# A change to a kernel

A Trainium2 kernel in raw Bass. Each change is traced through the code before it is run; then its result is given, and at the end why.

## The inputs

The reference program's inputs, by name, type and shape:

~~~text
x: float32 [16, 128, 256]
ctx_2048: float32 [16, 128, 256]
L0_attn_Wq: float32 [256, 256]
L0_attn_bq: float32 [256]
L0_attn_Wk: float32 [64, 256]
L0_attn_bk: float32 [64]
L0_attn_Wv: float32 [64, 256]
L0_attn_bv: float32 [64]
L0_attn_Wo: float32 [256, 256]
L0_attn_bo: float32 [256]
L0_attn_q_gain: float32 [16]
L0_xattn_time_decay: float32 [256]
L0_xattn_time_first: float32 [256]
L0_ffn_up_weight: float32 [1024, 256]
L0_ffn_down_weight: float32 [256, 1024]
L0_ffn_up_scale: float32 [1024]
L0_ffn_down_scale: float32 [256]
L0_ffn_output_scale: float32 [1]
~~~

## The kernel

This version passes the check below. Parts that the changes do not touch are left out, as marked.

~~~python
from contextlib import ExitStack
import numpy as np
import concourse.bass as bass
from concourse import mybir
ALU = mybir.AluOpType
ACT = mybir.ActivationFunctionType
F32 = mybir.dt.float32
F16 = mybir.dt.float16
BF16 = mybir.dt.bfloat16
I32 = mybir.dt.int32
AX_X = mybir.AxisListType.X
B, S, D = 16, 128, 256
H, KVH = 16, 4
HD = D // H
KVD = KVH * HD
NQK = H + KVH
QK = NQK * HD
DFF = 1024
T = 2
PAIRS = B // T
NC = D // 128
NJ = DFF // 128
E = D + 2 * KVD
REP = H // KVH
VW = 32
QTR = 32
BR = 96
HB = REP + 1
BLOCKS = T * HB + T
SEG = S + 1
MASKED = -1e30
RMS_EPS = 1.1920929e-07
LN_EPS = 1e-5
GAIN_LIMIT = 16.0
U_MAX = 60.0
U_MIN = -50.0
K_UP = 20.0
def build(nc, x, xT, ctxT, wqkv, biases, gains, wo, decay_in, first_in, up, down, up_s, down_s, out_s,
          rope_cos, rope_sin, ident_in, out):
    with ExitStack() as ctx:
        def sb(name, shape, dt=F32):
            return ctx.enter_context(nc.sbuf_tensor(name, shape, dt))
        def sem(name):
            return ctx.enter_context(nc.semaphore(name))
        banks = ctx.enter_context(nc.psum_tensor("banks", [128, 8, 512], F32))
        HID_N = 2
        XT_N = 4
        X_N = 3
        CTX_N = 2
        V_N = 4
        SQ_N = 1
        RSC_N = 2
        ROPE_N = 1
        ROT_N = 2
        QN_N = 2
        STACK_N = 3
        ROWS_N = 3
        PROBS_N = 3
        ATT_N = 1
        R1_N = 2
        X1_N = 2
        MV_N = 2
        KE_N = 2
        Z_N = 2
        X2_N = 3
        R3_N = 2
        OUT_N = 2
# ... lines 68 to 123 left out
        row_max = sb("row_max", [128, T * KVH, REP])
        shift = sb("shift", [128, S])
        probs = sb("probs", [128, PROBS_N, KVH, REP, S])
        prec = sb("prec", [128, T, H])
        att_un = sb("att_un", [128, T, REP, S])
        att = sb("att", [128, ATT_N, T, H, HD])
        attT_sb = sb("attT_sb", [128, NC, T, 128])
        r1 = sb("r1", [128, R1_N, T, D])
        x1 = sb("x1", [128, X1_N, T, D])
        stats = [sb(f"stats{n}", [128, MV_N, T, 3]) for n in range(3)]
        veps = [sb(f"veps{n}", [128, MV_N, T]) for n in range(3)]
        rstd = [sb(f"rstd{n}", [128, MV_N, T]) for n in range(3)]
        offset = [sb(f"offset{n}", [128, MV_N, T]) for n in range(3)]
        ke = sb("ke", [128, KE_N, NC, 2, T, SEG])
        state = sb("state", [128, 2 * NC * T * SEG + 1])
        ratio = sb("ratio", [128, NC, 2, T, S])
        newt = sb("newt", [128, NC, T, S])
        rec0 = sb("rec0", [128, NC, T, S])
        ny = sb("ny", [128, NC, T, S])
        z = sb("z", [128, Z_N, T, D])
        x2 = sb("x2", [128, X2_N, T, D])
        x2hi = sb("x2hi", [128, NC, T, S], F16)
        x2lo = sb("x2lo", [128, NC, T, S], F16)
        hid = sb("hid", [128, HID_N, 2, T * S])
        hid_hi = sb("hid_hi", [128, NJ, T * S], F16)
        hid_lo = sb("hid_lo", [128, NJ, T * S], F16)
        r3 = sb("r3", [128, R3_N, T, D])
        outb = sb("outb", [128, OUT_N, T, D])
        up_f = sb("up_f", [128, NC, DFF])
        dn_f = sb("dn_f", [128, NJ, D])
        tables = probs[:, 0].rearrange("p g j s -> p (g j s)")
        masked_f = tables[:, 0:4 * REP * QTR].rearrange("p (u j q) -> p u j q", u=4, j=REP)
        maskq_f = tables[:, 1024:1024 + REP * S].rearrange("p (j s) -> p j s", j=REP)
        later_f = probs[:, 1]
        spare = probs[0:BR, 2].rearrange("p g j s -> p (g j s)")
        bias_in = spare[:, 0:E + D]
        bias_rest = spare[:, E + D:2 * (E + D)]
        names = dict(
            qkv_mm=1, scores_mm=8, pv_mm=8, un_tr=2, attT_tr=1, wo_mm=1, x1T_tr=1, ny_tr=1, x2T_tr=1, up_mm=4, dn_mm=4,
            rows_mm=8, rows_max=8, max_tr=1, shift_done=1,
            v_out=1, sq_done=1, ssum_done=1, ln_rms=1, y0_done=1, ysq_done=1, vy_done=1, ny0_done=1,
            rscale_done=1, cos_done=1, sin_done=2, rot_done=1, qn_done=1, hi_done=1, lo_done=1, stack_done=2,
            probs_done=4, un_out=2, prec_done=1, att_done=1, attT_out=1,
            r1_done=1, ag1=1, ve1=1, rs1=1, x1_done=2,
            ek_done=2, kv_done=1, scan_done=1, ratio_done=2, ln_done=1, rec0_done=1, newt_done=1, guess_done=1,
            ny_done=1, z_done=1, ag2=1, ve2=1, rs2=1, x2_done=2,
            x2hi_done=1, x2lo_done=1, hid_done=8, hi0_done=1, hi1_done=1, hi2_done=1, hi3_done=1,
            lo0_done=1, lo1_done=1, lo2_done=1, lo3_done=1,
            o3_done=1, r3_done=1, ag3=1, ve3=1, rs3=1, out_done=2, of1=2, of2=2, of3=2, msq_done=1, vy3_done=1)
        ON = dict(
            qn_done="GGVVGGGV",
            hi_done="AGGGGAGA",
            lo_done="VGVVGGGG",
            stack_done="AVAAAAAA",
            kv_done="VGVVGVGG",
            newt_done="GGGVGGVG",
            guess_done="VVVGGVGV",
            lo2_done="GGGVGGVV",
            r3_done="GGVGVVVV")
        PJ = (0, 2, 4, 0, 2, 0, 6, 2)
        SC = (((2, 6), (2, 4)), ((0, 4), (2, 4)), ((6, 4), (0, 4)), ((2, 4), (6, 4)),
              ((0, 4), (0, 4)), ((4, 2), (2, 4)), ((6, 4), (6, 2)), ((2, 0), (4, 6)))
        PV = ((6, 7), (2, 3), (0, 1), (6, 7), (0, 1), (2, 3), (2, 3), (0, 1))
        AC = (6, 2, 0, 7, 0, 0, 5, 6)
        WO = (6, 2, 1, 6, 4, 4, 3, 3)
        X1 = (3, 6, 6, 6, 4, 2, 6, 5)
        YT = (0, 7, 0, 5, 3, 5, 3, 5)
        X2 = (7, 5, 6, 2, 7, 3, 7, 0)
        DN = (1, 4, 5, 6, 0, 1, 4, 6)
        UP = ((7, 6, 1, 0), (6, 5, 4, 7), (6, 2, 3, 4), (2, 4, 3, 3),
              (7, 2, 0, 1), (4, 7, 5, 6), (4, 7, 5, 6), (7, 5, 1, 7))
        IN_SBUF = ((0, 0, 1, 0), (0, 0, 1, 0), (0, 0, 1, 0), (0, 0, 1, 0),
                   (0, 0, 1, 0), (0, 0, 1, 0), (0, 0, 1, 0), (0, 0, 1, 0))
        LAST_IN_PSUM = (0, 0, 0, 0, 0, 0, 0, 1)
        WHOLE = ()
        FIRST = 2
        first_bank = banks[:, FIRST:FIRST + 2].rearrange("p b f -> p (b f)").bitcast(F16)
        sems = {n: sem(n) for n in names if n not in ON}
        sems.update({n + on: sem(n + on) for n in ON for on in sorted(set(ON[n]))})
        slots = dict(xT_in=XT_N, x_in=X_N, ctx_in=CTX_N, rows_in=ROWS_N, stored=OUT_N)
        moved = {n: [sem(f"{n}{k}") for k in range(slots[n])] for n in slots}
        project_in = [sem(f"project_in{c}") for c in range(NC)]
        first_xT_in = [sem(f"first_xT_in{c}") for c in range(NC)]
        idle_ready = sem("idle_ready")
        ident_half = sem("ident_half")
        first_tr = sem("first_tr")
        first_out = sem("first_out")
        bias_in_done = sem("bias_in_done")
        bias_out_in = sem("bias_out_in")
        bias_out_ready = sem("bias_out_ready")
        gains_in = sem("gains_in")
        rope_in = sem("rope_in")
        params_in = sem("params_in")
        wo_in = sem("wo_in")
        up_in = sem("up_in")
        down_in = sem("down_in")
        ident_done = sem("ident_done")
        bias_ones = sem("bias_ones")
        bias_ready = sem("bias_ready")
        eps_ready = sem("eps_ready")
        value_ready = sem("value_ready")
        masks_made = sem("masks_made")
        masks_ready = sem("masks_ready")
        pads_ready = sem("pads_ready")
        guard_ready = sem("guard_ready")
        gain_ready = sem("gain_ready")
        small_ready = sem("small_ready")
        rates_ready = sem("rates_ready")
        now_ready = sem("now_ready")
        decay_ready = sem("decay_ready")
        up_ready = sem("up_ready")
        dn_signs = sem("dn_signs")
        dn_ready = sem("dn_ready")
        def signal(name, p):
            return sems[name + ON[name][p]] if name in ON else sems[name]
        def done(eng, name, p, k=None):
            k = names[name] if k is None else k
            before = ON[name][:p].count(ON[name][p]) if name in ON else p
            eng.wait_ge(signal(name, p), before * names[name] + k)
        def turn(name, p):
            return p - 1 if name in ("rows_in", "xT_in") else p
        def arrival(name, p):
            return moved[name][turn(name, p) % slots[name]]
        def landed(eng, name, p):
            eng.wait_ge(arrival(name, p), 16 * (turn(name, p) // slots[name] + 1))
        def hidden(p, n):
            if n in WHOLE:
                return hid[:, p % HID_N]
            if IN_SBUF[p][n]:
                return hid[:, sum(IN_SBUF[q][n] for q in range(p)) % HID_N]
            return banks[:, UP[p][n]].rearrange("p (j s) -> p j s", j=2)
        def down_of(j):
            return dn_f[:, j] if j // 2 in WHOLE else dn_sb[:, j]
        def scaled(p):
            return banks[:, DN[p]].rearrange("p (t d) -> p t d", t=T) if LAST_IN_PSUM[p] else r3[:, p % R3_N]
        def alone(eng):
            eng.nop(nofuse=True)
# ... lines 261 to 264 left out
        PARAMS = 16 * len(params)
        ROPE_IN = 16 * len(rope_loads)
        GAINS = 7
        WARM = 8
        SMALL = 6
        MASKS = 8
        GUARDS = 3
# ... lines 272 to 274 left out
            def load_xT(p):
                sp.dma_start(xT_sb[:, p % XT_N], xT[p]).then_inc(arrival("xT_in", p), 16)
            def load_x(p):
                sp.dma_start(x_sb[:, p % X_N], x[p]).then_inc(arrival("x_in", p), 16)
            def load_ctx(p):
                sp.dma_start(ctxT_sb[:, p % CTX_N], ctxT[p]).then_inc(arrival("ctx_in", p), 16)
            def head_rows(p):
                done(sp, "stack_done", p)
                sp.dma_start_transpose(rows[:, p % ROWS_N], stack[:, p % STACK_N].rearrange("p b g r d -> p (b g r d)"))\
                    .then_inc(arrival("rows_in", p), 16)
            def store(p):
                done(sp, "out_done", p)
                sp.dma_start(out[p], outb[:, p % OUT_N]).then_inc(arrival("stored", p), 16)
# ... lines 288 to 365 left out
            def first_rows():
                done(pe, "stack_done", 0)
                pe.wait_ge(ident_half, 1)
                for b in range(BLOCKS):
                    mm = nc.tensor.transpose(first_bank[:, b * 128:(b + 1) * 128],
                                             stack[:, 0, b].rearrange("p g r d -> p (g r d)"), id_h[:])
                mm.then_inc(first_tr, 1)
            def rows_there(p):
                if p == 0:
                    pe.wait_ge(first_out, 2)
                else:
                    landed(pe, "rows_in", p)
# ... lines 378 to 422 left out
            def products(p, t):
                done(pe, "probs_done", p, 2 * (t + 1))
                if t == 0:
                    done(pe, "v_out", p)
                    if p == 0:
                        pe.wait_ge(value_ready, 1)
                for g in range(KVH):
                    r = VW * g
                    nc.tensor.matmul(banks[r:r + VW, PV[p][t], :], v_sb[:, p % V_N, t, g, :],
                                     probs[:, (T * p + t) % PROBS_N, g].rearrange("p j s -> p (j s)"),
                                     start=True, stop=True).then_inc(sems["pv_mm"], 1)
            def attention_to_tokens(p, t):
                done(pe, "un_out", p, t + 1)
                if p == 0 and t == 0:
                    pe.wait_ge(ident_done, 16)
                for j in range(REP):
                    mm = nc.tensor.transpose(banks[:, PV[p][t], j * 128:(j + 1) * 128], att_un[:, t, j, :], id_f[:])
                mm.then_inc(sems["un_tr"], 1)
            def attention_to_channels(p):
                done(pe, "att_done", p)
                a = att[:, p % ATT_N].rearrange("p t h d -> p t (h d)")
                for c in range(NC):
                    for t in range(T):
                        mm = nc.tensor.transpose(banks[:, AC[p], (2 * c + t) * 128:(2 * c + t + 1) * 128],
                                                 a[:, t, c * 128:(c + 1) * 128], id_f[:])
                mm.then_inc(sems["attT_tr"], 1)
            def project_out(p):
                done(pe, "attT_out", p)
                if p == 0:
                    pe.wait_ge(wo_in, 16)
                    pe.wait_ge(bias_out_ready, 4)
                nc.tensor.matmul(banks[:, WO[p]], ones_b[:], bias_rows[:, E:E + D].unsqueeze(1).to_broadcast([BR, T, D]),
                                 start=True, stop=False)
                for t in range(T):
                    for c in range(NC):
                        mm = nc.tensor.matmul(banks[:, WO[p], t * D:(t + 1) * D], attT_sb[:, c, t, :], wo_sb[:, c, :],
                                              start=False, stop=(t == T - 1 and c == NC - 1))
                mm.then_inc(sems["wo_mm"], 1)
            def x1_to_channels(p):
                done(pe, "x1_done", p)
                for c in range(NC):
                    for t in range(T):
                        mm = nc.tensor.transpose(banks[:, X1[p], (2 * c + t) * 128:(2 * c + t + 1) * 128],
                                                 x1[:, p % X1_N, t, c * 128:(c + 1) * 128], id_f[:])
                mm.then_inc(sems["x1T_tr"], 1)
            def mixed_to_tokens(p):
                done(pe, "ny_done", p)
                for t in range(T):
                    for c in range(NC):
                        mm = nc.tensor.transpose(banks[:, YT[p], t * D + c * 128:t * D + (c + 1) * 128], ny[:, c, t, :],
                                                 id_f[:])
                mm.then_inc(sems["ny_tr"], 1)
            def x2_to_channels(p):
                done(pe, "x2_done", p)
                for c in range(NC):
                    for t in range(T):
                        mm = nc.tensor.transpose(banks[:, X2[p], (2 * c + t) * 128:(2 * c + t + 1) * 128],
                                                 x2[:, p % X2_N, t, c * 128:(c + 1) * 128], id_f[:])
                mm.then_inc(sems["x2T_tr"], 1)
# ... lines 482 to 782 left out
        def _(act):
# ... lines 784 to 789 left out
            def masks():
                act.wait_ge(masks_made, 2)
                for u in range(4):
                    r = QTR * u
                    nc.scalar.activation(masked[r:r + QTR], masked_f[r:r + QTR, u], ACT.Copy).then_inc(masks_ready, 1)
                    nc.scalar.activation(later[r:r + QTR], later_f[r:r + QTR, u], ACT.Copy).then_inc(masks_ready, 1)
            def decay_rates():
                act.wait_ge(params_in, PARAMS)
                nc.scalar.activation(tdec2[:], tdec[:], ACT.Exp).then_inc(rates_ready, 1)
                act.wait_ge(rates_ready, 1)
                nc.scalar.activation(tdec[:], tdec2[:], ACT.Exp, scale=-1.0).then_inc(rates_ready, 1)
            def now_gains():
                act.wait_ge(small_ready, SMALL)
                nc.scalar.activation(now_gain[:], u_clip[:], ACT.Exp).then_inc(now_ready, 1)
            def up_signs():
                act.wait_ge(up_in, 16)
                nc.scalar.activation(up_sb[:], up_f[:], ACT.Sign).then_inc(up_ready, 1)
            def down_signs():
                act.wait_ge(down_in, 16)
                nc.scalar.activation(dn_f[:], dn_f[:], ACT.Sign).then_inc(dn_signs, 1)
            def down_weights():
                act.wait_ge(dn_signs, 1)
                act.wait_ge(small_ready, SMALL)
                for j in range(NJ):
                    nc.scalar.activation(down_of(j), dn_f[:, j], ACT.Copy, scale=ups_pow[:, j:j + 1]).then_inc(dn_ready, 1)
            def squares(p):
                done(act, "qkv_mm", p)
                nc.scalar.activation(sq[:, p % SQ_N].rearrange("p (t h) d -> p t (h d)", t=T), banks[:, PJ[p]:PJ[p] + T, 0:QK],
                                     ACT.Square, scale=HD ** -0.5).then_inc(sems["sq_done"], 1)
            def take_values(p):
                done(act, "qkv_mm", p)
                nc.scalar.activation(v_sb[:, p % V_N, :, :, 0:HD],
                                     banks[:, PJ[p]:PJ[p] + T, QK:E].rearrange("p t (g d) -> p t g d", g=KVH),
                                     ACT.Copy).then_inc(sems["v_out"], 1)
            def mean_log(p):
                done(act, "ssum_done", p)
                if p == 0:
                    act.wait_ge(eps_ready, 3)
                nc.scalar.activation(lnms[:], ssum[:], ACT.Ln, bias=rms_eps[:, 0:1]).then_inc(sems["ln_rms"], 1)
            def first_root(p):
                done(act, "ln_rms", p)
                nc.scalar.activation(y0[:], lnms[:], ACT.Exp, scale=-0.5).then_inc(sems["y0_done"], 1)
            def high_heads(p):
                done(act, "qn_done", p)
                nc.scalar.activation(stack[:, p % STACK_N, 0:T * HB, :, 0, :].rearrange("p b g d -> p (b g) d"),
                                     qn[:, p % QN_N], ACT.Copy).then_inc(signal("hi_done", p), 1)
            def swap_keys(p):
                done(act, "lo_done", p)
                done(act, "hi_done", p)
                k = stack[:, p % STACK_N, 0:T * HB].rearrange("p (t b) g r d -> p t b g r d", t=T)[:, :, REP]
                for to, of in ((0, 1), (1, 0)):
                    nc.scalar.activation(stack[:, p % STACK_N, T * HB:BLOCKS, :, to, :], k[:, :, :, of, :], ACT.Copy)\
                        .then_inc(signal("stack_done", p), 1)
            def first_rows_out():
                act.wait_ge(first_tr, 1)
                half = 8
                nc.scalar.activation(rows[:, 0, 0:half].rearrange("p b s -> p (b s)"), first_bank[:, 0:half * 128], ACT.Copy)\
                    .then_inc(first_out, 1)
            def exps(p, t, h):
                done(act, "scores_mm", p, KVH * (t + 1))
                b = SC[p][t][h]
                nc.scalar.activation(probs[:, (T * p + t) % PROBS_N, 2 * h:2 * h + 2].rearrange("p n j s -> p n (j s)"),
                                     banks[:, b:b + 2], ACT.Exp).then_inc(sems["probs_done"], 1)
            def take_products(p, t):
                done(act, "pv_mm", p, KVH * (t + 1))
                nc.scalar.activation(att_un[:, t].rearrange("p j s -> p (j s)"), banks[:, PV[p][t]], ACT.Copy)\
                    .then_inc(sems["un_out"], 1)
            def take_channels(p):
                done(act, "attT_tr", p)
                nc.scalar.activation(attT_sb[:].rearrange("p c t s -> p (c t s)"), banks[:, AC[p]], ACT.Copy)\
                    .then_inc(sems["attT_out"], 1)
            def keys(p):
                done(act, "x1T_tr", p)
                if p == 0:
                    act.wait_ge(small_ready, SMALL)
                for c in range(NC):
                    nc.scalar.activation(ke[:, p % KE_N, c, 1, :, 0:S], banks[:, X1[p], c * T * S:(c + 1) * T * S]
                                         .rearrange("p (t s) -> p t s", t=T), ACT.Exp, bias=k_bias[:, c:c + 1])\
                        .then_inc(sems["ek_done"], 1)
            def log_den(p):
                done(act, "ratio_done", p)
                nc.scalar.activation(newt[:], ratio[:, :, 1], ACT.Ln).then_inc(sems["ln_done"], 1)
            def first_rec(p):
                done(act, "ln_done", p)
                nc.scalar.activation(rec0[:], newt[:], ACT.Exp, scale=-1.0).then_inc(sems["rec0_done"], 1)
            def high_x2(p):
                done(act, "x2T_tr", p)
                nc.scalar.activation(x2hi[:].rearrange("p c t s -> p (c t s)"), banks[:, X2[p]], ACT.Copy)\
                    .then_inc(sems["x2hi_done"], 1)
            def relu(p, n):
                done(act, "up_mm", p, n + 1)
                if p == 0 and n == 0:
                    act.wait_ge(small_ready, SMALL)
                for s in range(2):
                    j = 2 * n + s
                    nc.scalar.activation(hidden(p, n)[:, s], banks[:, UP[p][n], s * T * S:(s + 1) * T * S],
                                         ACT.Relu, scale=ups_man[:, j:j + 1]).then_inc(sems["hid_done"], 1)
            def high_bits(p, n):
                done(act, "hid_done", p, 2 * n + 2)
                nc.scalar.activation(hid_hi[:, 2 * n:2 * n + 2], hidden(p, n), ACT.Copy)\
                    .then_inc(signal(f"hi{n}_done", p), 1)
            def normed(n, p):
                done(act, f"rs{n + 1}", p)
                done(act, f"of{n + 1}", p)
                rows_of, to, name = ((r1[:, p % R1_N], x1[:, p % X1_N], "x1_done"), (z[:, p % Z_N], x2[:, p % X2_N], "x2_done"),
                                     (r3[:, p % R3_N], outb[:, p % OUT_N], "out_done"))[n]
                for t in range(T):
                    nc.scalar.activation(to[:, t], rows_of[:, t, :], ACT.Identity, bias=offset[n][:, p % MV_N, t:t + 1],
                                         scale=rstd[n][:, p % MV_N, t:t + 1]).then_inc(signal(name, p), 1)
            masks()
            squares(0)
# ... lines 901 to 1115 left out
            high_bits(6, 1)
            done(act, "r3_done", 4)
            normed(1, 7)
            done(act, "lo2_done", 5)
# ... lines 1120 to 1140 left out
        @block.gpsimd
        def _(pool):
            def small_tables():
                nc.gpsimd.memset(half_neg[:], -0.5).then_inc(eps_ready, 1)
                nc.gpsimd.memset(rms_eps[:], RMS_EPS).then_inc(eps_ready, 1)
                nc.gpsimd.memset(zero[:], 0.0).then_inc(eps_ready, 1)
            def value_ones():
                nc.gpsimd.memset(v_sb[:].rearrange("p n t g d -> p (n t g) d")[:, :, HD:VW], 1.0).then_inc(value_ready, 1)
            def mask_tables():
                pool.wait_ge(eps_ready, 3)
                nc.gpsimd.affine_select(out=tables[:, 0:512], in_=zero[:].to_broadcast([128, 512]),
                                        compare_op=ALU.is_ge, fill=pool.to_reg(MASKED),
                                        base=-1, pattern=[[QTR, 4], [0, REP], [1, QTR]], channel_multiplier=-1)\
                    .then_inc(masks_made, 1)
                nc.gpsimd.affine_select(out=later_f.rearrange("p u h s -> p (u h s)"), in_=zero[:].to_broadcast([128, 16 * S]),
                                        compare_op=ALU.is_ge, fill=pool.to_reg(1.0),
                                        base=0, pattern=[[-QTR, 4], [QTR, 4], [-1, S]], channel_multiplier=1)\
                    .then_inc(masks_made, 1)
            def scan_pads():
                nc.gpsimd.memset(ke[:].rearrange("p b c a t s -> p (b c a t) s")[:, :, S:SEG], 0.0).then_inc(pads_ready, 1)
                nc.gpsimd.memset(state[:, 0:1], 0.0).then_inc(pads_ready, 1)
                nc.gpsimd.memset(shift[:], 0.0).then_inc(pads_ready, 1)
            def half_identity():
                pool.wait_ge(ident_done, 16)
                nc.gpsimd.tensor_copy(id_h[:], id_f[:]).then_inc(ident_half, 1)
            def split_out_biases():
                pool.wait_ge(bias_out_in, 16)
                rows_of, rest, to = bias_in[:, E:E + D], bias_rest[:, E:E + D], bias_rows[:, E:E + D]
                nc.gpsimd.tensor_copy(to, rows_of).then_inc(bias_out_ready, 1)
                pool.wait_ge(bias_out_ready, 1)
                nc.gpsimd.tensor_tensor(rest, rows_of, to, ALU.subtract).then_inc(bias_out_ready, 1)
                pool.wait_ge(bias_out_ready, 2)
                nc.gpsimd.tensor_copy(to[0:64], rest[0:64]).then_inc(bias_out_ready, 1)
                pool.wait_ge(bias_out_ready, 3)
                nc.gpsimd.tensor_tensor(to[0:32], rest[0:32], to[0:32], ALU.subtract).then_inc(bias_out_ready, 1)
            def guard_tables():
                pool.wait_ge(pads_ready, 3)
                pool.wait_ge(ident_done, 16)
                nc.gpsimd.affine_select(out=maskq_f.rearrange("p j s -> p (j s)"), in_=zero[:].to_broadcast([128, REP * S]),
                                        compare_op=ALU.is_ge, fill=pool.to_reg(MASKED),
                                        base=0, pattern=[[0, REP], [-1, S]], channel_multiplier=1)\
                    .then_inc(guard_ready, 1)
                nc.gpsimd.tensor_copy(id_b[:], id_f[:]).then_inc(guard_ready, 1)
                pool.wait_ge(guard_ready, 2)
                nc.gpsimd.tensor_copy(maskq_sb[:], maskq_f).then_inc(guard_ready, 1)
            def decays():
                pool.wait_ge(rates_ready, 2)
                for c in range(NC):
                    nc.gpsimd.tensor_copy(dec_sb[:, c].rearrange("p a t s -> p (a t s)"),
                                          tdec[:, c:c + 1].to_broadcast([128, 2 * T * SEG])).then_inc(decay_ready, 1)
                pool.wait_ge(decay_ready, 2)
                nc.gpsimd.memset(dec_sb[:].rearrange("p c a t s -> p (c a t) s")[:, :, S:SEG], 0.0).then_inc(decay_ready, 1)
            def inverse_root(n, p):
                done(pool, f"ag{n + 1}", p)
                if p == 0 and n == 0:
                    pool.wait_ge(eps_ready, 3)
                alone(pool)
                nc.gpsimd.tensor_scalar(veps[n][:, p % MV_N], stats[n][:, p % MV_N, :, 2], 1.0 / D, LN_EPS, ALU.mult, ALU.add)\
                    .then_inc(sems[f"ve{n + 1}"], 1)
            def root(n, p):
                done(pool, f"ve{n + 1}", p)
                nc.gpsimd.tensor_tensor(rstd[n][:, p % MV_N], veps[n][:, p % MV_N], half_neg[:], ALU.pow)\
                    .then_inc(sems[f"rs{n + 1}"], 1)
            def scale_heads(p):
                done(pool, "rscale_done", p)
                done(pool, "rot_done", p)
                nc.gpsimd.tensor_tensor(qn[:, p % QN_N], rot[:, p % ROT_N], rscale[:, p % RSC_N].unsqueeze(2)
                                        .to_broadcast([128, T * NQK, HD]), ALU.mult).then_inc(signal("qn_done", p), 1)
            def high_heads(p):
                done(pool, "qn_done", p)
                nc.gpsimd.tensor_copy(stack[:, p % STACK_N, 0:T * HB, :, 0, :].rearrange("p b g d -> p (b g) d"),
                                      qn[:, p % QN_N]).then_inc(signal("hi_done", p), 1)
            def low_heads(p):
                done(pool, "hi_done", p)
                heads = stack[:, p % STACK_N, 0:T * HB].rearrange("p b g r d -> p (b g) r d")
                nc.gpsimd.tensor_tensor(heads[:, :, 1], qn[:, p % QN_N], heads[:, :, 0], ALU.subtract)\
                    .then_inc(signal("lo_done", p), 1)
            def keys_by_context(p):
                landed(pool, "ctx_in", p)
                done(pool, "ek_done", p)
                k = ke[:, p % KE_N]
                nc.gpsimd.tensor_tensor(k[:, :, 0, :, 0:S], k[:, :, 1, :, 0:S], ctxT_sb[:, p % CTX_N], ALU.mult)\
                    .then_inc(signal("kv_done", p), 1)
            def den_by_rec(p):
                done(pool, "rec0_done", p)
                nc.gpsimd.tensor_tensor(newt[:], ratio[:, :, 1], rec0[:], ALU.mult).then_inc(signal("newt_done", p), 1)
            def num_by_rec(p):
                done(pool, "rec0_done", p)
                nc.gpsimd.tensor_tensor(ratio[:, :, 0], ratio[:, :, 0], rec0[:], ALU.mult).then_inc(signal("guess_done", p), 1)
            def low_bits(p, n):
                done(pool, f"hi{n}_done", p)
                nc.gpsimd.tensor_tensor(hid_lo[:, 2 * n:2 * n + 2], hidden(p, n),
                                        hid_hi[:, 2 * n:2 * n + 2], ALU.subtract).then_inc(signal(f"lo{n}_done", p), 1)
            def add_out(p):
                done(pool, "o3_done", p)
                nc.gpsimd.tensor_tensor(r3[:, p % R3_N], r3[:, p % R3_N], x2[:, p % X2_N], ALU.add)\
                    .then_inc(signal("r3_done", p), 1)
            nc.gpsimd.memset(idle[:], 0.0).then_inc(idle_ready, 1)
            small_tables()
            mask_tables()
            value_ones()
            scan_pads()
            half_identity()
            split_out_biases()
            guard_tables()
            scale_heads(0)
            scale_heads(1)
            high_heads(1)
            low_heads(1)
            high_heads(2)
            high_heads(3)
            scale_heads(4)
            decays()
            inverse_root(0, 0)
            high_heads(4)
            low_heads(4)
            root(0, 0)
            inverse_root(0, 1)
            scale_heads(5)
            root(0, 1)
            low_heads(5)
            den_by_rec(0)
            scale_heads(6)
            inverse_root(0, 2)
            high_heads(6)
            root(0, 2)
            low_heads(6)
            inverse_root(1, 0)
            root(1, 0)
            keys_by_context(1)
            den_by_rec(1)
            low_bits(0, 2)
            low_heads(7)
            inverse_root(0, 3)
            den_by_rec(2)
            inverse_root(1, 1)
            root(1, 1)
            inverse_root(0, 4)
            root(0, 3)
            root(0, 4)
            add_out(0)
            inverse_root(1, 2)
            root(1, 2)
            keys_by_context(4)
            inverse_root(0, 5)
            root(0, 5)
            low_bits(1, 2)
            num_by_rec(3)
            add_out(1)
            den_by_rec(4)
            inverse_root(1, 3)
            num_by_rec(4)
            root(1, 3)
            inverse_root(2, 0)
            inverse_root(2, 1)
            low_bits(2, 2)
            inverse_root(0, 6)
            root(2, 0)
            root(0, 6)
            root(2, 1)
            inverse_root(1, 4)
            den_by_rec(5)
            root(1, 4)
            inverse_root(0, 7)
            root(0, 7)
            inverse_root(2, 2)
            root(2, 2)
            keys_by_context(6)
            inverse_root(1, 5)
            root(1, 5)
            keys_by_context(7)
            num_by_rec(6)
            low_bits(4, 2)
            add_out(3)
            inverse_root(1, 6)
            root(1, 6)
            den_by_rec(7)
            low_bits(5, 2)
            inverse_root(1, 7)
            root(1, 7)
            inverse_root(2, 3)
            root(2, 3)
            inverse_root(2, 4)
            root(2, 4)
            inverse_root(2, 5)
            root(2, 5)
            inverse_root(2, 6)
            root(2, 6)
            inverse_root(2, 7)
            root(2, 7)
        @block.vector
        def _(dve):
            nc.vector.memset(ones_b[:], 0.0).then_inc(bias_ones, 1)
            dve.wait_ge(bias_ones, 1)
            for r in (0, 32, 64):
                nc.vector.memset(ones_b[r:r + 1], 1.0).then_inc(bias_ones, 1)
            def split(a, b, landing, ready):
                dve.wait_ge(landing, 16)
                nc.vector.tensor_copy(bias_rows[:, a:b], bias_in[:, a:b]).then_inc(ready, 1)
                dve.wait_ge(ready, 1)
                nc.vector.tensor_tensor(bias_rest[:, a:b], bias_in[:, a:b], bias_rows[:, a:b], ALU.subtract).then_inc(ready, 1)
                dve.wait_ge(ready, 2)
                nc.vector.tensor_copy(bias_rows[0:64, a:b], bias_rest[0:64, a:b]).then_inc(ready, 1)
                dve.wait_ge(ready, 3)
                nc.vector.tensor_tensor(bias_rows[0:32, a:b], bias_rest[0:32, a:b], bias_rows[0:32, a:b], ALU.subtract)\
                    .then_inc(ready, 1)
            def split_biases():
                split(0, E, bias_in_done, bias_ready)
            def gains_constants():
                nc.vector.memset(gain_b[:], -0.5).then_inc(gain_ready, 1)
                dve.wait_ge(gains_in, 16)
                nc.vector.tensor_tensor(gain_sq[:], gain_in[:], gain_in[:], ALU.mult).then_inc(gain_ready, 1)
                dve.wait_ge(gain_ready, 2)
                nc.vector.tensor_reduce(gain_top[:], gain_sq[:], AX_X, ALU.max).then_inc(gain_ready, 1)
                nc.vector.tensor_scalar(gain_b[:, :, 0:H], gain_in[:].unsqueeze(1).to_broadcast([128, T, H]),
                                        -0.5 * HD ** -0.5, None, ALU.mult).then_inc(gain_ready, 1)
                dve.wait_ge(gain_ready, 4)
                nc.vector.tensor_scalar(small_f[:], gain_top[:], GAIN_LIMIT * GAIN_LIMIT, None, ALU.is_le)\
                    .then_inc(gain_ready, 1)
                dve.wait_ge(gain_ready, 5)
                nc.vector.tensor_scalar(flags[:, 0:1], small_f[:], 0.5, None, ALU.is_gt).then_inc(gain_ready, 1)
                nc.vector.tensor_scalar(flags[:, 1:2], small_f[:], 0.5, None, ALU.is_lt).then_inc(gain_ready, 1)
            def small_constants():
                dve.wait_ge(params_in, PARAMS)
                nc.vector.tensor_scalar(u_clip[:], tfirst[:], U_MAX, U_MIN, ALU.min, ALU.max).then_inc(small_ready, 1)
                nc.vector.tensor_scalar(ups_pow[:].bitcast(I32), ups_sb[:].bitcast(I32), 0x7F800000, None,
                                        ALU.bitwise_and).then_inc(small_ready, 1)
                nc.vector.tensor_scalar(ups_man[:].bitcast(I32), ups_sb[:].bitcast(I32), -0x7F800001, 0x3F800000,
                                        ALU.bitwise_and, ALU.bitwise_or).then_inc(small_ready, 1)
                nc.vector.tensor_scalar(dsc_b[:], dsc_b[:], osc_b[:, 0:1], None, ALU.mult).then_inc(small_ready, 1)
                dve.wait_ge(small_ready, 4)
                nc.vector.tensor_scalar(u_rest[:], u_clip[:], -1.0, K_UP, ALU.mult, ALU.add).then_inc(small_ready, 1)
                dve.wait_ge(small_ready, 5)
                nc.vector.tensor_scalar(k_bias[:], u_rest[:], K_UP, None, ALU.min).then_inc(small_ready, 1)
            def row_maxima(p):
                a = SC[p][0][0]
                for n in range(T * KVH):
                    done(dve, "rows_mm", p, n + 1)
                    nc.vector.tensor_reduce(row_max[:, n], banks[:, a].rearrange("p (j s) -> p j s", j=REP), AX_X,
                                            ALU.max).then_inc(sems["rows_max"], 1)
                done(dve, "max_tr", p)
                nc.vector.tensor_scalar(shift[0:T * H], banks[0:T * H, a + 1, 0:S], -1.0, None, ALU.mult)\
                    .then_inc(sems["shift_done"], 1)
            def head_sums(p):
                done(dve, "sq_done", p)
                nc.vector.tensor_reduce(ssum[:], sq[:, p % SQ_N], AX_X, ALU.add).then_inc(sems["ssum_done"], 1)
            def newton_rms(p):
                done(dve, "y0_done", p)
                if p == 0:
                    dve.wait_ge(gain_ready, GAINS)
                nc.vector.tensor_tensor(ysq[:], y0[:], y0[:], ALU.mult).then_inc(signal("ysq_done", p), 1)
                done(dve, "ysq_done", p)
                nc.vector.scalar_tensor_tensor(vy[:], ssum[:], RMS_EPS, ysq[:], ALU.add, ALU.mult)\
                    .then_inc(signal("vy_done", p), 1)
                done(dve, "vy_done", p)
                nc.vector.scalar_tensor_tensor(ny0[:], vy[:], 3.0, y0[:], ALU.subtract, ALU.mult)\
                    .then_inc(signal("ny0_done", p), 1)
                done(dve, "ny0_done", p)
                nc.vector.tensor_tensor(rscale[:, p % RSC_N], ny0[:], gain_b[:].rearrange("p t h -> p (t h)"), ALU.mult)\
                    .then_inc(signal("rscale_done", p), 1)
            def rope_sines(p):
                done(dve, "qkv_mm", p)
# ... lines 1403 to 1408 left out
                half = HD // 2
                for to, of in ((0, half), (half, 0)):
                    s = sin_sb[:, to:to + half].unsqueeze(1).unsqueeze(1).to_broadcast([128, T, NQK, half])
                    nc.vector.tensor_tensor(to_rows[:, :, :, to:to + half], q[:, :, :, of:of + half], s, ALU.mult)\
                        .then_inc(sems["sin_done"], 1)
            def rope_cosines(p):
                done(dve, "sin_done", p)
                q = banks[:, PJ[p]:PJ[p] + T, 0:QK].rearrange("p t (h d) -> p t h d", d=HD)
                nc.vector.tensor_tensor(q, q, cos_sb[:].unsqueeze(1).unsqueeze(1).to_broadcast([128, T, NQK, HD]), ALU.mult)\
                    .then_inc(sems["cos_done"], 1)
            def rope_sum(p):
                done(dve, "cos_done", p)
                done(dve, "sin_done", p)
                nc.vector.tensor_tensor(rot[:, p % ROT_N].rearrange("p (t h) d -> p t (h d)", t=T),
                                        banks[:, PJ[p]:PJ[p] + T, 0:QK],
                                        rope_b[:, p % ROPE_N].rearrange("p (t h) d -> p t (h d)", t=T), ALU.add)\
                    .then_inc(sems["rot_done"], 1)
            def first_rows_out():
                dve.wait_ge(first_tr, 1)
                half = 8
                nc.vector.tensor_copy(rows[:, 0, half:BLOCKS].rearrange("p b s -> p (b s)"),
                                      first_bank[:, half * 128:BLOCKS * 128]).then_inc(first_out, 1)
            def scale_heads(p):
                done(dve, "rscale_done", p)
                done(dve, "rot_done", p)
                nc.vector.tensor_tensor(qn[:, p % QN_N], rot[:, p % ROT_N], rscale[:, p % RSC_N].unsqueeze(2)
                                        .to_broadcast([128, T * NQK, HD]), ALU.mult).then_inc(signal("qn_done", p), 1)
            def low_heads(p):
                done(dve, "hi_done", p)
                heads = stack[:, p % STACK_N, 0:T * HB].rearrange("p b g r d -> p (b g) r d")
                nc.vector.tensor_tensor(heads[:, :, 1], qn[:, p % QN_N], heads[:, :, 0], ALU.subtract)\
                    .then_inc(signal("lo_done", p), 1)
            def swap_keys(p):
                done(dve, "lo_done", p)
                done(dve, "hi_done", p)
                k = stack[:, p % STACK_N, 0:T * HB].rearrange("p (t b) g r d -> p t b g r d", t=T)[:, :, REP]
                for to, of in ((0, 1), (1, 0)):
                    nc.vector.tensor_copy(stack[:, p % STACK_N, T * HB:BLOCKS, :, to, :], k[:, :, :, of, :])\
                        .then_inc(signal("stack_done", p), 1)
            def attend_norm(p):
                done(dve, "un_tr", p)
                o = banks[:, PV[p][0]:PV[p][0] + T].rearrange("p t (j g d) -> p (t j) g d", j=REP, g=KVH)
                nc.vector.reciprocal(prec[:].rearrange("p t (j g) -> p (t j) g", j=REP), o[:, :, :, HD])\
                    .then_inc(sems["prec_done"], 1)
                done(dve, "prec_done", p)
                nc.vector.tensor_tensor(att[:, p % ATT_N].rearrange("p t (j g) d -> p (t j) g d", j=REP), o[:, :, :, 0:HD],
                                        prec[:].rearrange("p t (j g) -> p (t j) g", j=REP).unsqueeze(3)
                                        .to_broadcast([128, T * REP, KVH, HD]), ALU.mult).then_inc(sems["att_done"], 1)
            def residual(p):
                done(dve, "wo_mm", p)
                landed(dve, "x_in", p)
                nc.vector.tensor_tensor(r1[:, p % R1_N].rearrange("p t d -> p (t d)"), banks[:, WO[p]],
                                        x_sb[:, p % X_N].rearrange("p t d -> p (t d)"), ALU.add).then_inc(sems["r1_done"], 1)
            def moments(n, p):
                done(dve, ("r1_done", "z_done", "r3_done")[n], p)
                rows_of = (r1[:, p % R1_N], z[:, p % Z_N], r3[:, p % R3_N])[n]
                nc.vector.bn_stats(stats[n][:, p % MV_N].rearrange("p t k -> p (t k)"), rows_of.rearrange("p t d -> p d t"))\
                    .then_inc(sems[f"ag{n + 1}"], 1)
            def offsets(n, p):
                done(dve, f"rs{n + 1}", p)
                nc.vector.scalar_tensor_tensor(offset[n][:, p % MV_N], stats[n][:, p % MV_N, :, 1], -1.0, rstd[n][:, p % MV_N],
                                               ALU.mult, ALU.mult).then_inc(signal(f"of{n + 1}", p), T)
            def normed(n, p):
                done(dve, f"rs{n + 1}", p)
                rows_of, to, name = ((r1[:, p % R1_N], x1[:, p % X1_N], "x1_done"), (z[:, p % Z_N], x2[:, p % X2_N], "x2_done"),
                                     (r3[:, p % R3_N], outb[:, p % OUT_N], "out_done"))[n]
                for t in range(T):
                    nc.vector.tensor_scalar(to[:, t], rows_of[:, t, :], stats[n][:, p % MV_N, t, 1:2], rstd[n][:, p % MV_N, t:t + 1],
                                            ALU.subtract, ALU.mult).then_inc(signal(name, p), 1)
            W = NC * T * SEG
            def scan(p):
                done(dve, "kv_done", p)
                if p == 0:
                    dve.wait_ge(decay_ready, 3)
                    dve.wait_ge(pads_ready, 3)
                nc.vector.tensor_tensor_scan(state[:, 1:2 * W + 1], dec_sb[:].rearrange("p c a t s -> p (c a t s)"),
                                             ke[:, p % KE_N].rearrange("p c a t s -> p (c a t s)"), 0.0, ALU.mult, ALU.add)\
                    .then_inc(sems["scan_done"], 1)
            def mix(p):
                done(dve, "scan_done", p)
                if p == 0:
                    dve.wait_ge(now_ready, 1)
                for c in range(NC):
                    nc.vector.scalar_tensor_tensor(
                        ratio[:, c].rearrange("p a t s -> p (a t) s"),
                        ke[:, p % KE_N, c].rearrange("p a t s -> p (a t) s")[:, :, 0:S], now_gain[:, c:c + 1],
                        state[:, 0:2 * W].rearrange("p (c n s) -> p c n s", c=NC, s=SEG)[:, c, :, 0:S],
                        ALU.mult, ALU.add).then_inc(sems["ratio_done"], 1)
            def keys_by_context(p):
                landed(dve, "ctx_in", p)
                done(dve, "ek_done", p)
                k = ke[:, p % KE_N]
                nc.vector.tensor_tensor(k[:, :, 0, :, 0:S], k[:, :, 1, :, 0:S], ctxT_sb[:, p % CTX_N], ALU.mult)\
                    .then_inc(signal("kv_done", p), 1)
            def den_by_rec(p):
                done(dve, "rec0_done", p)
                nc.vector.tensor_tensor(newt[:], ratio[:, :, 1], rec0[:], ALU.mult).then_inc(signal("newt_done", p), 1)
            def num_by_rec(p):
                done(dve, "rec0_done", p)
                nc.vector.tensor_tensor(ratio[:, :, 0], ratio[:, :, 0], rec0[:], ALU.mult).then_inc(signal("guess_done", p), 1)
            def refine(p):
                done(dve, "newt_done", p)
                done(dve, "guess_done", p)
                nc.vector.scalar_tensor_tensor(ny[:], newt[:], 2.0, ratio[:, :, 0], ALU.subtract, ALU.mult)\
                    .then_inc(sems["ny_done"], 1)
            def add_mixed(p):
                done(dve, "ny_tr", p)
                done(dve, "x1_done", p)
                nc.vector.tensor_tensor(z[:, p % Z_N].rearrange("p t d -> p (t d)"), x1[:, p % X1_N].rearrange("p t d -> p (t d)"),
                                        banks[:, YT[p]], ALU.subtract).then_inc(sems["z_done"], 1)
            def low_x2(p):
                done(dve, "x2hi_done", p)
                nc.vector.tensor_tensor(x2lo[:].rearrange("p c t s -> p (c t s)"), banks[:, X2[p]],
                                        x2hi[:].rearrange("p c t s -> p (c t s)"), ALU.subtract)\
                    .then_inc(sems["x2lo_done"], 1)
            def low_bits(p, n):
                done(dve, f"hi{n}_done", p)
                nc.vector.tensor_tensor(hid_lo[:, 2 * n:2 * n + 2], hidden(p, n),
                                        hid_hi[:, 2 * n:2 * n + 2], ALU.subtract).then_inc(signal(f"lo{n}_done", p), 1)
            def scale_out(p):
                done(dve, "dn_mm", p)
                nc.vector.tensor_tensor(scaled(p), banks[:, DN[p]].rearrange("p (t d) -> p t d", t=T),
                                        dsc_b[:].unsqueeze(1).to_broadcast([128, T, D]), ALU.mult)\
                    .then_inc(sems["o3_done"], 1)
            def add_out(p):
                done(dve, "o3_done", p)
                nc.vector.tensor_tensor(r3[:, p % R3_N], scaled(p), x2[:, p % X2_N], ALU.add)\
                    .then_inc(signal("r3_done", p), 1)
            split_biases()
            gains_constants()
# ... lines 1539 to 1725 left out
            done(dve, "ratio_done", 6)
            scan(7)
            low_x2(5)
            low_bits(4, 0)
            den_by_rec(6)
            normed(2, 1)
            refine(6)
            done(dve, "out_done", 1)
            scale_out(3)
            low_bits(4, 1)
            add_mixed(6)
            moments(1, 6)
            mix(7)
            low_bits(4, 3)
            moments(2, 3)
            offsets(1, 6)
            low_bits(5, 0)
            low_bits(5, 1)
            num_by_rec(7)
            refine(7)
            low_x2(6)
            landed(dve, "stored", 0)
            normed(2, 2)
            add_mixed(7)
            done(dve, "out_done", 2)
            scale_out(4)
            moments(1, 7)
            low_bits(5, 3)
            add_out(4)
            offsets(1, 7)
            low_bits(6, 0)
            moments(2, 4)
            landed(dve, "stored", 1)
            normed(2, 3)
            low_bits(6, 1)
            low_x2(7)
            done(dve, "out_done", 3)
            scale_out(5)
            add_out(5)
            low_bits(6, 2)
            low_bits(6, 3)
            moments(2, 5)
            landed(dve, "stored", 2)
            normed(2, 4)
            low_bits(7, 0)
            done(dve, "out_done", 4)
            scale_out(6)
            low_bits(7, 1)
            low_bits(7, 2)
            add_out(6)
            low_bits(7, 3)
            landed(dve, "stored", 3)
            normed(2, 5)
            moments(2, 6)
            scale_out(7)
            done(dve, "out_done", 5)
            add_out(7)
            moments(2, 7)
            landed(dve, "stored", 4)
            normed(2, 6)
            landed(dve, "stored", 5)
            normed(2, 7)
def kernel(x, ctx_2048, L0_attn_Wq, L0_attn_bq, L0_attn_Wk, L0_attn_bk, L0_attn_Wv, L0_attn_bv, L0_attn_Wo,
           L0_attn_bo, L0_attn_q_gain, L0_xattn_time_decay, L0_xattn_time_first, L0_ffn_up_weight,
           L0_ffn_down_weight, L0_ffn_up_scale, L0_ffn_down_scale, L0_ffn_output_scale):
    import concourse.bacc as bacc
    from concourse.bass_utils import run_bass_kernel_spmd
    def a(v):
        return np.asarray(v)
    order = np.arange(H).reshape(KVH, REP).transpose(1, 0).reshape(H)
    wq = a(L0_attn_Wq).reshape(H, HD, D)[order].reshape(D, D)
    bq = a(L0_attn_bq).reshape(H, HD)[order].reshape(D)
    def chunked(w):
        return np.ascontiguousarray(w.reshape(-1, 128, w.shape[1]).transpose(1, 0, 2))
    def to_channels(v):
        return np.ascontiguousarray(a(v).reshape(PAIRS, T, S, NC, 128).transpose(0, 4, 3, 1, 2))
    inv_freq = (np.float32(1.0) / np.float32(10000.0) ** (np.arange(0, HD, 2, dtype=np.float32) / np.float32(HD)))
    freqs = np.outer(np.arange(S, dtype=np.float32), inv_freq.astype(np.float32)).astype(np.float32)
    cos, sin = np.cos(freqs), np.sin(freqs)
    arrays = {
        "x": np.ascontiguousarray(a(x).reshape(PAIRS, T, S, D).transpose(0, 2, 1, 3)),
        "xT": to_channels(x),
        "ctxT": to_channels(ctx_2048),
        "wqkv": chunked(np.concatenate([wq, a(L0_attn_Wk), a(L0_attn_Wv)]).T),
        "biases": np.concatenate([bq, a(L0_attn_bk), a(L0_attn_bv), a(L0_attn_bo)]),
        "gains": a(L0_attn_q_gain)[order],
        "wo": chunked(a(L0_attn_Wo).T.reshape(H, HD, D)[order].reshape(D, D)),
        "decay_in": np.ascontiguousarray(a(L0_xattn_time_decay).reshape(NC, 128).T),
        "first_in": np.ascontiguousarray(a(L0_xattn_time_first).reshape(NC, 128).T),
        "up": chunked(a(L0_ffn_up_weight).T),
        "down": chunked(a(L0_ffn_down_weight).T),
        "up_s": np.ascontiguousarray(a(L0_ffn_up_scale).reshape(NJ, 128).T),
        "down_s": a(L0_ffn_down_scale),
        "out_s": a(L0_ffn_output_scale),
        "rope_cos": np.concatenate([cos, cos], 1).astype(np.float32),
        "rope_sin": np.concatenate([sin, -sin], 1).astype(np.float32),
        "ident_in": np.eye(128, dtype=np.float32),
    }
    nc = bacc.Bacc("TRN2", target_bir_lowering=False, num_devices=1)
    args = [nc.dram_tensor(f"{n}_dram", v.shape, F32, kind="ExternalInput").ap() for n, v in arrays.items()]
    result = nc.dram_tensor("out_dram", (PAIRS, S, T, D), F32, kind="ExternalOutput").ap()
    build(nc, *args, result)
    r = run_bass_kernel_spmd(nc, [{f"{n}_dram": v for n, v in arrays.items()}], core_ids=[0])
    got = r.results[0]["out_dram"]
    return np.ascontiguousarray(got.reshape(PAIRS, S, T, D).transpose(0, 2, 1, 3)).reshape(B, S, D)
~~~

## The check

Each version is built for the chip and then run in the instruction-level simulator with its race detector on. The run must end, and the outputs must be finite and agree with the reference within bounds. A version can fail by a data race, a semaphore race, a deadlock, NaN or inf, wrong values, a read of memory that it has not written, or a refusal by the build. The simulator fills memory that was never written with NaN and refuses most reads of bytes that still belong to an earlier tile.

## Change 1, to the kernel above

~~~diff
--- before.py
+++ after.py
@@ -179,7 +179,8 @@
             newt_done="GGGVGGVG",
             guess_done="VVVGGVGV",
             lo2_done="GGGVGGVV",
-            r3_done="GGVGVVVV")
+            r3_done="GGVGVVVV",
+            ve3="GGGGGGGV")
         PJ = (0, 2, 4, 0, 2, 0, 6, 2)
         SC = (((2, 6), (2, 4)), ((0, 4), (2, 4)), ((6, 4), (0, 4)), ((2, 4), (6, 4)),
               ((0, 4), (0, 4)), ((4, 2), (2, 4)), ((6, 4), (6, 2)), ((2, 0), (4, 6)))
@@ -1196,7 +1197,7 @@
                     pool.wait_ge(eps_ready, 3)
                 alone(pool)
                 nc.gpsimd.tensor_scalar(veps[n][:, p % MV_N], stats[n][:, p % MV_N, :, 2], 1.0 / D, LN_EPS, ALU.mult, ALU.add)\
-                    .then_inc(sems[f"ve{n + 1}"], 1)
+                    .then_inc(signal(f"ve{n + 1}", p), 1)
             def root(n, p):
                 done(pool, f"ve{n + 1}", p)
                 nc.gpsimd.tensor_tensor(rstd[n][:, p % MV_N], veps[n][:, p % MV_N], half_neg[:], ALU.pow)\
@@ -1326,7 +1327,6 @@
             root(2, 5)
             inverse_root(2, 6)
             root(2, 6)
-            inverse_root(2, 7)
             root(2, 7)
         @block.vector
         def _(dve):
@@ -1464,6 +1464,10 @@
                 rows_of = (r1[:, p % R1_N], z[:, p % Z_N], r3[:, p % R3_N])[n]
                 nc.vector.bn_stats(stats[n][:, p % MV_N].rearrange("p t k -> p (t k)"), rows_of.rearrange("p t d -> p d t"))\
                     .then_inc(sems[f"ag{n + 1}"], 1)
+            def variances(n, p):
+                done(dve, f"ag{n + 1}", p)
+                nc.vector.tensor_scalar(veps[n][:, p % MV_N], stats[n][:, p % MV_N, :, 2], 1.0 / D, LN_EPS, ALU.mult, ALU.add)\
+                    .then_inc(signal(f"ve{n + 1}", p), 1)
             def offsets(n, p):
                 done(dve, f"rs{n + 1}", p)
                 nc.vector.scalar_tensor_tensor(offset[n][:, p % MV_N], stats[n][:, p % MV_N, :, 1], -1.0, rstd[n][:, p % MV_N],
@@ -1781,6 +1785,7 @@
             done(dve, "out_done", 5)
             add_out(7)
             moments(2, 7)
+            variances(2, 7)
             landed(dve, "stored", 4)
             normed(2, 6)
             landed(dve, "stored", 5)
~~~

### Trace

1. The diff, hunk by hunk.
 - `ON` gains `ve3="GGGGGGGV"`, so semaphore `ve3` becomes `ve3G` and `ve3V`.
 - `inverse_root` increments `signal(f"ve{n + 1}", p)` in place of `sems[...]`.
 - The GpSimd call `inverse_root(2, 7)` goes; `root(2, 7)` stays.
 - VectorE gains `variances(n, p)`, which reads `stats[n]` slot p % 2, column 2, and writes `veps[n]` slot p % 2.
 - VectorE calls `variances(2, 7)` between `moments(2, 7)` and `landed(dve, "stored", 4)`.

2. Semaphore names. `sems` is built from `names` not in `ON`, then updated with `n + on`, giving `ve3G` and `ve3V`; plain `ve3` no longer exists. The printed users of it are `inverse_root` (through `signal`), `root` (through `done`, which calls `signal`) and `variances`. For n = 0 and 1, `signal("ve1", p)` falls through to `sems["ve1"]`. The string has eight letters, so p = 7 indexes the V. The named semaphores go from 86 to 87; with 14 in `moved` and a few dozen singles, the total stays well below the 256 that the Trainium skill gives per core.

3. Counts on `ve3`.
 - p = 0: `before` is 0, and `root(2, 0)` waits `ve3G >= 1`.
 - p = 3: it waits `ve3G >= 4`.
 - p = 6: it waits `ve3G >= 7`, and seven GpSimd calls, p = 0 to 6, increment it.
 - p = 7: `"GGGGGGG".count("V")` is 0, so it waits `ve3V >= 1`, incremented once by `variances(2, 7)`.

 In the printed order `inverse_root(2, 0)` and `inverse_root(2, 1)` both precede `root(2, 0)`, so could `ve3G >= 1` be met by the p = 1 increment? Both come from one engine with a strict FIFO queue, and that pair is unchanged. `ve3V` has one incrementer, so no different increment can meet its wait.

4. Is the input of `variances(2, 7)` complete? `moments(2, 7)` writes `stats[2][:, 1]` with `.then_inc(sems["ag3"], 1)`. `variances` opens with `done(dve, "ag3", 7)`, that is `ag3 >= 8`, which all eight `moments(2, ...)` must supply. The skill's Vector page warns that back-to-back VectorE instructions do not make a read-after-write safe without a semaphore; this wait supplies one.

5. Who last used the bytes of `veps[2]` slot 1? `inverse_root(2, 5)` wrote them and `root(2, 5)` read them, both on GpSimd. Can VectorE overwrite them while `root(2, 5)` is still reading? `root(2, 5)` increments `rs3` to 6 on completion, and VectorE's `normed(2, 5)` begins with `done(dve, "rs3", 5)`, `rs3 >= 6`, before `moments(2, 6)` and everything after. The sixth increment cannot come from p = 6, because `inverse_root(2, 6)` needs `ag3 >= 7` from a later VectorE instruction. The overwrite is therefore ordered. `inverse_root(2, 6)` and `root(2, 6)`, possibly in flight, touch slot 0, separate bytes.

6. The removed block took with it `done(pool, "ag3", 7)` and a nop. What did that wait protect for `root(2, 7)`? It writes `rstd[2]` slot 1, last read by `normed(2, 5)` on VectorE. The remaining chain is `done(dve, "out_done", 5)` (`>= 12`), `add_out(7)`, `r3_done`, `moments(2, 7)`, `ag3`, `variances`, `ve3V`, then `root(2, 7)`. The `out_done` wait covers completion of `normed(2, 5)`, so the write comes after. `half_neg` was already covered by GpSimd's earlier `eps_ready` wait.

7. Can a cycle form? VectorE waits at `variances` only on its own `moments`. Next `normed(2, 6)` needs `rs3 >= 7` from `root(2, 6)`, whose inputs need `ag3 >= 7`; GpSimd reaches it without needing p = 7. Then `root(2, 7)` needs `ve3V`, already issued on VectorE, and `normed(2, 7)` needs `rs3 >= 8`. The last GpSimd instruction blocks nothing behind it. No cycle.

8. Operands. `tensor_scalar` on VectorE takes an fp32 SBUF input [128, 2] of step 3, two immediates, and an fp32 SBUF output [128, 2]. Only one tensor input exists, so there is no two-quadrant case. The arithmetic is the old formula, `1.0 / D` then `LN_EPS`, with M2 in column 2, so `normed(2, 7)` receives equivalent values. No buffer grows.

9. Left-out lines include most of the ACT and VectorE schedules; the verdict does not rest on them, since the new accesses sit in the printed tail. The riskiest new access is the VectorE write of `veps[2]` slot 1 after GpSimd's `root(2, 5)`; it is closed by `done(dve, "rs3", 5)` inside `normed(2, 5)`. The read by `root(2, 7)` is closed by `ve3V >= 1`. No fault was found, so the forecast is a pass.

Verdict before the run: it passes the check (chance of passing: 95 in 100).

### Result

The version passed the check. It also gave the right result on a Trainium2 chip.

## Why change 1 passed

A near version failed with a semaphore race:

~~~text
SemaphoreRace: DVE (I-5749) increments semaphore 160:ve3 from 7 to 8 and is not ordered after Pool (I-4941)'s wait for it >= 7, which can be met by Pool (I-4939) (incremented it to 7) and also by this update: on hardware the wait may pass after either.
~~~

From that version to this one:

~~~diff
--- before.py
+++ after.py
@@ -180,5 +180,6 @@
             guess_done="VVVGGVGV",
             lo2_done="GGGVGGVV",
-            r3_done="GGVGVVVV")
+            r3_done="GGVGVVVV",
+            ve3="GGGGGGGV")
         PJ = (0, 2, 4, 0, 2, 0, 6, 2)
         SC = (((2, 6), (2, 4)), ((0, 4), (2, 4)), ((6, 4), (0, 4)), ((2, 4), (6, 4)),
@@ -1197,5 +1198,5 @@
                 alone(pool)
                 nc.gpsimd.tensor_scalar(veps[n][:, p % MV_N], stats[n][:, p % MV_N, :, 2], 1.0 / D, LN_EPS, ALU.mult, ALU.add)\
-                    .then_inc(sems[f"ve{n + 1}"], 1)
+                    .then_inc(signal(f"ve{n + 1}", p), 1)
             def root(n, p):
                 done(pool, f"ve{n + 1}", p)
@@ -1467,5 +1468,5 @@
                 done(dve, f"ag{n + 1}", p)
                 nc.vector.tensor_scalar(veps[n][:, p % MV_N], stats[n][:, p % MV_N, :, 2], 1.0 / D, LN_EPS, ALU.mult, ALU.add)\
-                    .then_inc(sems[f"ve{n + 1}"], 1)
+                    .then_inc(signal(f"ve{n + 1}", p), 1)
             def offsets(n, p):
                 done(dve, f"rs{n + 1}", p)
~~~

The place most easily broken is the count on `ve3` once two engines produce it. `root(2, 6)` waits through `done(pool, "ve3", 6)`. On one shared semaphore that is `ve3 >= 7`, and VectorE's `variances(2, 7)` raises the same semaphore from 7 to 8. Nothing makes that VectorE increment wait for the GpSimd wait to have passed: `variances` waits only `ag3 >= 8`, which VectorE's own `moments` supply.

The near version's message says this: the DVE update "is not ordered after Pool (I-4941)'s wait for it >= 7", which Pool (I-4939) is meant to meet. Those are likely `root(2, 6)` and `inverse_root(2, 6)`; the message gives only ids.

The line that prevents it is `ve3="GGGGGGGV"` in `ON`, together with `signal(f"ve{n + 1}", p)` in both producers. GpSimd then increments `ve3G` seven times and VectorE increments `ve3V` once. `root(2, 6)` waits `ve3G >= 7`; `root(2, 7)` waits `ve3V >= 1`. The rule comes from the message: a wait must not be reachable by an increment that is ordered neither after it nor after the increments that it counts.

The bytes are ordered separately: `done(dve, "rs3", 5)` in `normed(2, 5)` precedes the new write to `veps[2]` slot 1.

The trace in hindsight. The forecast was right. Step 3 decided it: it recounts the seven GpSimd increments of `ve3G` and the single one of `ve3V`, which is what the near version lacks. Steps 4 to 6 close the data order by `ag3 >= 8`, `rs3 >= 6` and `out_done >= 12`, and these recount correctly.

Step 2 also recounts correctly where it says "The named semaphores go from 86 to 87": `names` holds 77 entries, and splitting each of the nine old `ON` names in two raises the total to 86. The change adds one, as the step says, and the build passed.

The pass settles the doubts about name lookup and a cycle. Step 9 says that left-out lines exist and does not rest on them.

To carry over. When one pass of a counted semaphore's producer moves to another engine, check whether the new engine's increment can meet an earlier pass's wait; if nothing orders it after that wait or after the increments that the wait counts, a separate semaphore per engine, with counts taken per engine, removes the race.
